# A change to a kernel

A Trainium2 kernel in raw Bass. Each change is traced through the code before it is run; then its result is given, and at the end why.

## The inputs

From the reference program:

~~~python
kernel_name = 'mk_gps_d1_gnn_r8_0906a6'
~~~

The reference program's inputs, by name, type and shape:

~~~text
x: float32 [12500, 256]
src: int32 [212500]
dst: int32 [212500]
L0_gnn_W1: float32 [256, 128]
L0_gnn_b1: float32 [128]
L0_gnn_W2: float32 [128, 256]
L0_gnn_b2: float32 [256]
L0_mix_W_qk: float32 [2, 256, 256]
L0_mix_b_qk: float32 [2, 256]
L0_mix_W_v: float32 [256, 256]
L0_mix_b_v: float32 [256]
L0_mix_gamma: float32 [256]
L0_mix_beta: float32 [256]
L0_ffn_attention_mask: float32 [8, 1, 1, 512]
L0_ffn_wr: float32 [256, 1]
L0_ffn_br: float32 [1]
L0_ffn_w1: float32 [256, 1024]
L0_ffn_b1: float32 [1024]
L0_ffn_w2: float32 [1024, 256]
L0_ffn_b2: float32 [256]
~~~

## The kernel

This version passes the check below. Parts that the changes do not touch are left out, as marked.

~~~python
import concourse.bass as bass
from concourse import mybir
from contextlib import ExitStack
import math
def gps_layer_kernel(nc, x, src, dst, W1, b1, W2, b2, W_qk, b_qk, W_v, b_v, gamma, beta, attention_mask, wr, br,
                     w1, fb1, w2, fb2, out):
    f32, bf16, i32, i16 = mybir.dt.float32, mybir.dt.bfloat16, mybir.dt.int32, mybir.dt.int16
    ALU, ACT, AX = mybir.AluOpType, mybir.ActivationFunctionType, mybir.AxisListType
    ds = bass.ds
    P = 128
    N, D = x.shape
    F = W1.shape[1]
    HID = w1.shape[1]
# ... lines 14 to 19 stand in the diff
    PAIR = 2 * HALF
    PAIRS = 4 * math.ceil(math.ceil(E / (PAIR * P)) / 4)
    SUB = 32
# ... lines 23 to 31 left out
    ROW = PAIR * P
# ... lines 33 to 36 left out
    GROUP = 14
    GROUPS = TILES // GROUP
    DEG_GROUPS = 4
    UNITS = PAIRS // UNIT // DEG_GROUPS
# ... lines 41 to 45 left out
    KSEL = max(1, int(0.5 * N)) - 1
# ... lines 47 to 53 left out
    with ctx:
        def sb(name, shape, dt=f32):
            return ctx.enter_context(nc.sbuf_tensor(name, shape, dt))
        def sem(name):
            return ctx.enter_context(nc.semaphore(name))
        table = [nc.dram_tensor(f"table{i}", [TILES * P, F], f32).ap() for i in range(2)]
        base_rows = nc.dram_tensor("base_rows", [TILES * P, D], f32).ap()
        xs = sb("xs", [P, TILES, D])
        acc = sb("acc", [P, TILES + 1, F])
# ... lines 63 to 67 left out
        ident = sb("ident", [P, P])
        rstd = sb("rstd", [P, TILES])
        nmr = sb("nmr", [P, TILES])
        dinv = sb("dinv", [P, TILES])
        wts = sb("wts", [P, TILES])
        ctl = sb("ctl", [1, PAIRS + 1, 4], i32)
        gW1 = folded[:, 0:KD * F].rearrange("p (k f) -> p k f", k=KD)
        Pmix, rest = folded[:, KD * F:KD * (F + D)].rearrange("p (k d) -> p k d", k=KD), KD * (F + D)
        gW2, crow, wrrow = (folded[:, rest + i * D:rest + (i + 1) * D] for i in range(3))
        from_base, below_base = (folded[:, rest + 3 * D + i * P:rest + 3 * D + (i + 1) * P] for i in range(2))
        b1row = sb("b1row", [P, F])
        fb2row = sb("fb2row", [P, D])
        fb1col = sb("fb1col", [P, KH])
        brcol = sb("brcol", [P, 1])
        wide = sb("wide", [1, 1], i32)
        epscol = sb("epscol", [P, 1])
        base_col = sb("base_col", [P, 2 * PAIRS])
        sm = sb("sm", [P, 64])
# ... lines 86 to 88 left out
        def carve(*dims, dt=f32, start=None):
            if start is not None:
                at[0] = start
            n = math.prod(dims)
            words = n if dt not in (bf16, i16) else n // 2
            v = arena[:, at[0]:at[0] + words]
            at[0] += words
            assert at[0] <= ARENA, at[0]
            if dt != f32:
                v = v.bitcast(dt)
            names = " ".join("abcd"[:len(dims)])
            sizes = {"abcd"[i]: dims[i] for i in range(len(dims))}
            return v if len(dims) == 1 else v.rearrange(f"p ({names}) -> p {names}", **sizes)
# ... lines 102 to 122 left out
        S_even = carve(2, HALF, P)
# ... lines 124 to 128 left out
        Wq = xn
# ... lines 130 to 140 left out
        bvrow = carve(D)
        assert at[0] <= ARENA - 2 * HALF * P
        def S_of(layer, par, h):
# ... lines 144 to 156 stand in the diff
        eq = carve(TILES)
        colsum = carve(TILES)
        BITS = 3
        CAND = (1 << BITS) - 1
        ROUNDS = [(b, min(BITS, 31 - b)) for b in range(0, 31, BITS)][::-1]
        part = carve(CAND)
        cand = carve(CAND)
# ... lines 164 to 166 left out
        before = carve(TILES)
# ... lines 168 to 191 left out
        rrow = accf[0:1, 4 * ROW:4 * ROW + 26 * PAIRS].rearrange("p (r n) -> p r n", r=13)
        low_row = rrow[:, 5, PAIRS:PAIRS + ALL_UNITS]
        low_of = carve(ALL_UNITS, start=ARENA - PAIRS)
        steps32 = carve(SUBS * TILES, start=ARENA - PAIRS - SUBS * TILES)
# ... lines 196 to 207 stand in the diff
        def h1_slot(n):
            return bank[XT_BUFS + n % H1_SLOTS][:, 0:F]
        s_tail_zero = sem("x_tail_zeroed")
        s_xtail = sem("x_tail_loaded")
# ... lines 212 to 248 left out
        s_gath = [[sem(f"gathered{h}_{k}") for k in range(HALF // 2)] for h in range(4)]
        s_S = [[sem(f"S_ready{i}_{h}") for h in range(2)] for i in range(2)]
        s_sum = [[sem(f"visit_summed{i}_{h}") for h in range(2)] for i in range(2)]
        s_fl = [[sem(f"visit_added{i}_{h}") for h in range(2)] for i in range(2)]
# ... lines 253 to 266 left out
        s_mET = sem("mix_exps_transposed")
        s_mEe = sem("mix_exps_evacuated")
        s_mG = sem("mix_sums_ready")
# ... lines 270 to 282 stand in the diff
        s_var = sem("ff_variance_ready")
        s_sd = sem("ff_deviation_ready")
        s_ln = sem("ff_ln_ready")
        s_lT = sem("ff_ln_transposed")
        s_lTe = sem("ff_lnT_evacuated")
        s_h = sem("ff_hidden_halves_ready")
        s_H = sem("ff_gelu_halves_ready")
        s_y = sem("ff_rows_ready")
        s_yb = sem("ff_rows_biased")
        s_base = sem("base_rows_ready")
        s_basew = sem("base_rows_written")
        s_wd = sem("weighted_rows_ready")
        s_part = sem("selection_partials")
        s_cnt = sem("selection_counts")
# ... lines 297 to 303 left out
        base_t = base_rows.rearrange("(t p) d -> p t d", p=P)
# ... lines 305 to 308 left out
        def bc(ap, shape):
            return ap.broadcast_to(shape)
        own_table = "the kernel's own control table holds no other"
        def within(eng, value, least, most):
            return eng.snap(nc.s_assert_within(value, least, most, skip_runtime_bounds_check_because=own_table))
        def control_words(engine_type, g, first, n):
            _, words = nc.values_load_multi_w_load_instructions(
# ... lines 316 to 318 left out
        def places(eng, word):
            return [(within(eng, (word >> (16 * h + 7)) & (P - 1), 0, TILES - 1),
                     within(eng, (word >> (16 * h)) & (P - 1), 0, P - 1)) for h in range(2)]
        def next_turns(eng, word):
            return [within(eng, (word >> (16 + 8 * h)) & (P - 1), 0, P - 1) for h in range(2)]
# ... lines 324 to 329 stand in the diff
            begin = eng.snap(begin)
            windows = [within(eng, (word >> (8 * h)) & 0xFF, 1, TILES) for h in range(2)]
            return [(begin, windows[0]), (eng.snap(begin + windows[0] + 1), windows[1])]
        @block.sync
        def _(sp):
# ... lines 335 to 343 left out
            def load_x(g):
                tiles = slice(g * GROUP, min((g + 1) * GROUP, TILES - 1))
                sp.dma_start(xs[:, tiles, :], x_tiles[:, tiles, :]).then_inc(s_x[g], 16)
# ... lines 347 to 351 left out
            sp.wait_ge(s_tail_zero, 1)
            sp.dma_start(xs[0:LAST, TILES - 1, :], x[(TILES - 1) * P:N, :]).then_inc(s_xtail, 16)
            sp.dma_start(gW2[:, :], W2).then_inc(s_small, 16)
            sp.dma_start(b1row[:, :], row(b1)).then_inc(s_small, 16)
            sp.dma_start(crow[:, :], row(b2)).then_inc(s_small, 16)
            sp.dma_start(wrrow[:, :], row(wr.rearrange("d o -> (d o)"))).then_inc(s_small, 16)
            sp.dma_start(fb2row[:, :], row(fb2)).then_inc(s_small, 16)
            sp.dma_start(brcol[:, :], row(br)).then_inc(s_small, 16)
# ... lines 360 to 365 left out
            for first, past in TABLE1_PARTS:
                sp.wait_ge(s_hAe, past)
                sp.dma_start(table_t[0][:, first:past, :], acc[:, first:past, :]).then_inc(s_tab1, 16)
            with sp.Fori(0, TILES) as t:
                sp.wait_ge(s_fin, t + 1)
                sp.dma_start(table_t[1][:, ds(t, 1), :], acc[:, ds(t, 1), :]).then_inc(s_tab2, 16)
            sp.wait_ge(s_mixed, 1)
# ... lines 373 to 389 stand in the diff
                if j in STORED_BY_ACT:
                    continue
# ... lines 392 to 406 left out
        def _(pool):
            pool.memset(dst_rows_i[0:PAIRS, EDGES_IN_LAST:ROW], PAD_NODE).then_inc(s_pad, 1)
            pool.memset(src_rows_i[0:PAIRS, EDGES_IN_LAST:ROW], 0).then_inc(s_pad, 1)
            pool.memset(xs[:, TILES - 1, :], 0.0).then_inc(s_tail_zero, 1)
            pool.memset(ident[:, :], 0.0).then_inc(s_issue, 1)
# ... lines 412 to 429 left out
            pool.tensor_scalar(q_by_lane, lanes32[:, 0:WIN * LANE], float(SUB), None, ALU.mult).then_inc(s_const, 1)
# ... lines 431 to 437 left out
            def gather_layer(layer):
                for gg in range(sets):
                    pool.wait_ge(s_idx, layer * sets + gg + 1)
                    for i in range(SETS):
                        for h in range(2):
                            pool.wait_ge(s_sum[layer][h], gg * SETS + i + 1)
# ... lines 444 to 455 left out
            pool.wait_ge(s_tab1, 16 * len(TABLE1_PARTS))
            gather_layer(0)
# ... lines 458 to 463 stand in the diff
            for e in range(2):
                for b in range(PAIR // 4):
# ... lines 466 to 469 left out
                    act.activation(to[:, :, 4 * b:4 * b + 4], view, ACT.Copy).then_inc(s_eTe, 1)
            def evacuate_x(n):
# ... lines 472 to 474 left out
                act.activation(xTA[:, n % XT_BUFS, :], bank[n % XT_BUFS][:, 0:D], ACT.Copy).then_inc(s_TAe, 1)
            def evacuate_h1(n):
# ... lines 477 to 481 left out
                act.activation(acc[:, n, :], h1_slot(n), ACT.Copy, scale=both[:, n:n + 1]).then_inc(s_hAe, 1)
            def deviations(g):
                act.wait_ge(s_mvA, g + 1)
                act.activation(rstd[:, g * GROUP:(g + 1) * GROUP], ssq, ACT.Sqrt, bias=epscol[:, 0:1],
                               scale=1.0 / D).then_inc(s_sdA, 1)
# ... lines 487 to 501 left out
            act.dma_start(Wk, W_qk[1].rearrange("(k p) e -> p k e", p=P)).then_inc(s_mz, 16)
            act.dma_start(Wv, W_v.rearrange("(k p) e -> p k e", p=P)).then_inc(s_mz, 16)
            act.dma_start(bvrow, row(b_v)).then_inc(s_mz, 16)
            def mix(t, n):
                act.wait_ge(s_mG, t + 1)
                for j in range(2):
                    tile = 2 * t + j if isinstance(t, int) else act.snap(t * 2 + j)
                    last = act.activation(xn[:, j, :], xs[:, ds(tile, 1), :].rearrange("p a d -> p (a d)"), ACT.Identity,
                                          bias=nmr[:, ds(tile, 1)], scale=rstd[:, ds(tile, 1)])
                last.then_inc(s_mxn, 1)
                act.wait_ge(s_mT, t + 1)
                act.activation(xT.rearrange("p k n -> p (k n)"), pT[:, :], ACT.Copy).then_inc(s_mTe, 1)
                act.wait_ge(s_mb, t + 1)
                act.activation(sm[:, 22:24], sm[:, 20:22], ACT.Exp)
                for k in range(KD):
                    last = act.activation(ET[:, k, 0:n], pK[:, 2 * k * P:2 * k * P + n], ACT.Exp, bias=sm[:, 24 + k:25 + k],
                                          accum_out=sm[:, 26 + k:27 + k])
                last.then_inc(s_mE, 1)
                act.wait_ge(s_mET, t + 1)
                act.activation(En.rearrange("p j k n -> p (j k n)"), pE[:, :], ACT.Copy).then_inc(s_mEe, 1)
            with act.Fori(0, TWOS - 1) as t:
# ... lines 523 to 529 stand in the diff
            act.wait_ge(s_m3, 2)
            act.activation(sm[:, 34:36], sm[:, 32:34], ACT.Sqrt, bias=epscol[:, 0:1]).then_inc(s_m2, 1)
# ... lines 532 to 559 stand in the diff
                    last = act.activation(xs[:, t, :], xs[:, t, :], ACT.Copy, scale=selw[:, t:t + 1])
                last.then_inc(s_wsel, 1)
# ... lines 562 to 565 left out
        def _(pe):
# ... lines 567 to 571 left out
            def transpose_edges(e):
                pe.wait_ge((s_rowsf, s_srcf)[e], 1)
                rows = (dst_rows, src_rows)[e]
# ... lines 575 to 729 left out
            pe.wait_ge(s_mz, 16 * 3)
            pe.sem_inc(s_mG, 1)
            def pair_of_layer_1(gg, par, mixing, last_pair=False):
# ... lines 733 to 735 left out
                _, extra = control_words(mybir.EngineType.PE, g, 1, 2)
# ... lines 737 to 750 left out
            for c in range(KD):
                for k in range(KD):
# ... lines 753 to 759 stand in the diff
                                               ident[:, :])
            last.then_inc(s_m1, 1)
# ... lines 762 to 780 left out
                    pair_of_layer_1(gg, par, False)
            for par in range(2):
# ... lines 783 to 828 stand in the diff
                g = gg * 2 + par
# ... lines 830 to 878 stand in the diff
            def link(ins):
                steps[0] += 1
                ins.then_inc(s_dve, 1)
                dve.wait_ge(s_dve, steps[0])
            dve.memset(epscol[:, :], EPS)
            dve.wait_ge(s_mean, 1)
            dve.tensor_tensor(gW1[:, :, :], gW1[:, :, :], bc(bank[4][:, 0:F].rearrange("p (a f) -> p a f", a=1), [P, KD, F]),
                              ALU.subtract).then_inc(s_w1c, 1)
# ... lines 887 to 896 left out
            def stats_of_tile(n):
                if n % GROUP == 0:
                    dve.wait_ge(s_x[n // GROUP], 16)
                if n == TILES - 1:
                    dve.wait_ge(s_xtail, 16)
                return dve.bn_stats(statsA[:, n % GROUP, :], xs[:, n, :])
            def sums_of_stats(last):
# ... lines 904 to 910 left out
                dve.sem_inc(s_mvA, 1)
            def scales_of_group(g):
# ... lines 913 to 916 left out
                dve.tensor_tensor(both[:, gs], rstd[:, gs], dinv[:, gs], ALU.mult).then_inc(s_both, 1)
# ... lines 918 to 922 left out
            m_r, done_r, one_r = rrow[:, 5, 0:PAIRS], rrow[:, 6, 0:PAIRS], rrow[:, 7, 0:PAIRS]
# ... lines 924 to 981 left out
            def control_table():
# ... lines 983 to 987 left out
                link(dve.memset(one_r, 1.0))
                link(dve.tensor_tensor(span_i, hi_r, lo_r, ALU.subtract))
# ... lines 990 to 995 stand in the diff
                link(dve.memset(flag_r, 0.0))
                link(dve.tensor_tensor(flag_r[:, 0:PAIRS + 1], rel_r[:, 1:PAIRS + 2], rel_r[:, 0:PAIRS + 1], ALU.subtract))
# ... lines 998 to 1116 left out
                def step(ins):
                    k[0] += 1
                    ins.then_inc(s_mch, 1)
                    dve.wait_ge(s_mch, t * 5 + k[0])
# ... lines 1121 to 1174 left out
            dve.wait_ge(s_mu, TWOS)
# ... lines 1176 to 1188 left out
            dve.sem_inc(s_m3, 1)
# ... lines 1190 to 1202 left out
            dve.tensor_tensor(crow[:, :], crow[:, :], pT[:, 0:D], ALU.add).then_inc(s_mixed, 1)
# ... lines 1204 to 1208 left out
            flags, = control_words(mybir.EngineType.DVE, PAIRS, 1, 1)
            tend, _ = stage(dve, flags, 0)
            dve.wait_ge(s_fl[0][1], PAIRS)
# ... lines 1212 to 1280 stand in the diff
                    dve.wait_ge(s_fl[1][1], g1)
                    build_main(1, 0, g1, 1, turns[1])
            def prepare_selection():
# ... lines 1284 to 1292 left out
            pair_of_layer_2(0)
            with dve.Fori(1, PAIRS - 1) as g:
                pair_of_layer_2(g)
# ... lines 1296 to 1316 stand in the diff
            link(dve.tensor_tensor(wts[:, TILES - 1:TILES], wts[:, TILES - 1:TILES], lower[:, LAST:LAST + 1], ALU.mult))
            link(dve.tensor_tensor(wts[:, TILES - 1:TILES], wts[:, TILES - 1:TILES], sm[:, 57:58], ALU.add))
# ... lines 1319 to 1325 stand in the diff
            link(dve.tensor_scalar(ws, wts[:, :], sm[:, 58:59], None, ALU.mult))
            link(dve.tensor_tensor(ws[:, TILES - 1:TILES], ws[:, TILES - 1:TILES], lower[:, LAST:LAST + 1], ALU.mult))
            link(dve.tensor_tensor(ws[:, TILES - 1:TILES], ws[:, TILES - 1:TILES], sm[:, 57:58], ALU.add))
            for i, (b, n) in enumerate(ROUNDS):
# ... lines 1330 to 1332 left out
                for c in range(m):
                    last = dve.tensor_scalar(reach[:, c, :], ws, cand[:, c:c + 1], 0.0, ALU.is_ge, ALU.add,
# ... lines 1335 to 1343 stand in the diff
            link(dve.tensor_scalar(key, key, sm[:, 58:59], None, ALU.mult))
            thr = key
            link(dve.tensor_scalar(gt, wts[:, :], thr, 0.0, ALU.is_gt, ALU.add, accum_out=sm[:, 51:52]))
            link(dve.memset(colsum, 0.0))
# ... lines 1348 to 1362 stand in the diff
                    last = dve.scalar_tensor_tensor(slots[i][:, j, :], xs[:, t, :], selw[:, t:t + 1],
                                                    slots[i][:, j, :], ALU.mult, ALU.add)
# ... lines 1365 to 1370 left out
            for i in range(STEPS):
                dve.wait_ge(s_tl[i], 16)
                first = selected_rows(i)
                if i == STEPS - 1:
                    first.then_inc(s_tf, 1)
# ... lines 1376 to 1380 left out
def kernel(**inputs):
# ... lines 1382 to 1386 left out
    arrays, args = {}, []
    for name in _INS:
        a = _np.ascontiguousarray(inputs[name])
        arrays[f"in_{name}_dram"] = a
        args.append(nc.dram_tensor(f"in_{name}_dram", a.shape, _mybir.dt.from_np(a.dtype), kind="ExternalInput").ap())
    for i, (shape, dtype) in enumerate(_OUTS):
        dt = _mybir.dt.from_np(_np.dtype(dtype))
        args.append(nc.dram_tensor(f"out_{i}_dram", shape, dt, kind="ExternalOutput").ap())
# ... lines 1395 to 1398 left out
~~~

## The check

Each version is built for the chip and then run in the instruction-level simulator with its race detector on. The run must end, and the outputs must be finite and agree with the reference within bounds. A version can fail by a data race, a semaphore race, a deadlock, NaN or inf, wrong values, a read of memory that it has not written, or a refusal by the build. The simulator fills memory that was never written with NaN and refuses most reads of bytes that still belong to an earlier tile. The race detector takes semaphore waits and drains, with what follows from them, as order. Queue order serves between TensorE's matmuls and transposes, except in the row-tile case below; on another engine it does not order a compute instruction's write after an earlier compute instruction's read, whatever the distance. It also counts as data races, when nothing orders them, two engines on one PSUM bank and 32-partition quadrant, reads included; two matmuls from different row tiles of one tiling mode into one bank and quadrant; and two Pool instructions in which different Q7 cores both read or both write the same 16 partitions, the cores being counted from each operand's start partition. A wait on an engine's compute instruction covers its earlier compute instructions. Most reads of SBUF or PSUM bytes last written under another tensor's name are refused, padding included.

## Change 1, to the kernel above

~~~diff
--- before.py
+++ after.py
@@ -14,6 +14,7 @@
     E = src.shape[0]
     TILES = math.ceil(N / P)
     TWOS = TILES // 2
+    LAST_TWO = TWOS - 1
     LAST = N - (TILES - 1) * P
     KD, KH = D // P, HID // P
     HALF = 8
@@ -144,13 +145,22 @@
             return (S_odd if layer == 0 and par == 1 else S_even)[:, h]
         fw1 = carve(KD, HID, start=after_S)
         fw2 = carve(KH, D)
-        xnD = gW1[:, :, :].rearrange("p k f -> p (k f)")
-        x1 = carve(D)
-        ln = carve(D)
-        base = carve(D)
-        aggs = carve(F)
-        H = carve(KH, P)
-        T3 = H[:, KH - 3:KH, :]
+        H_rows = carve(KH - 1, 2 * P)
+        aggT = H_rows[:, 0, :]
+        xsT = H_rows[:, 1:1 + KD, :]
+        ln = H_rows[:, 1 + KD:1 + 2 * KD, :]
+        lnT = H_rows[:, 1 + 2 * KD:1 + 3 * KD, :]
+        assert KH == 2 + 3 * KD and 2 * P == D
+        H_last_row = gW1[:, :, :].rearrange("p k f -> p (k f)")
+        aggs = [carve(F), b1row[:, :]]
+        xn_rows = xs[:, TILES - 2:TILES, :]
+        x_end = S_even.rearrange("p h c n -> p (h c n)")[:, 0:2 * D].rearrange("p (j d) -> p j d", j=2)
+        H_end_row = S_even.rearrange("p h c n -> p (h c n)")[:, 2 * D:2 * D + 2 * P]
+        assert 2 * D + 2 * P <= HALF * P
+        def H_of(h, two=None):
+            if h < KH - 1:
+                return H_rows[:, h, :]
+            return H_end_row if isinstance(two, int) and two == LAST_TWO else H_last_row
         ones_m = carve(P, start=0)
         lower = carve(P)
         gt = carve(TILES)
@@ -196,12 +206,15 @@
         stats = sb("stats", [P, 6])
         stats2 = sb("stats2", [P, 2, 6])
         mv = sb("mv", [P, 2])
+        mv2 = sb("mv2", [P, 2, 2])
         bank = [ctx.enter_context(nc.psum_tensor(f"bank{i}", [P, 512], f32)) for i in range(8)]
         def visit_sum(layer, par, h):
             return bank[(4, 6)[h] if layer == 0 and par == 1 else h][:, 0:F]
         pT, pK, pE, pG = bank[2], bank[3], bank[2], bank[5]
-        pY1, pY = bank[3], bank[4]
-        pH = [bank[5], bank[6]]
+        pY1, pY, pA = bank[3], [bank[4], bank[5]], bank[6]
+        pH = [bank[5], bank[6], bank[2], bank[3]]
+        pCount, pBefore, pOver = bank[0], bank[1], bank[6]
+        unused_product = bank[7][:, 2 * P:2 * P + D]
         pDeg = bank[7]
         both = wts
         ramp2 = bank[7][:, 0:2 * P]
@@ -270,13 +283,13 @@
         s_mu = sem("mix_sums_added")
         s_mch2 = sem("mix_sum_chain")
         s_mz = sem("mix_weights_loaded")
-        s_wq = sem("query_weights_loaded")
         s_m1, s_m2, s_m3 = sem("lambda_pe"), sem("lambda_evacuated"), sem("lambda_dve")
         s_mixed = sem("mixer_folded")
         s_fw = sem("ff_weights_loaded")
         s_aggs = sem("agg_scaled")
         s_dxn = sem("ff_xn_ready")
         s_dT = sem("ff_first_transposed")
+        s_routed = sem("ff_rows_routed")
         s_dTe = sem("ff_first_evacuated")
         s_y1 = sem("mixed_rows_ready")
         s_dch = sem("ff_vector_chain")
@@ -324,6 +337,11 @@
         def stage(eng, word, k):
             rel = eng.snap(word >> (8 * k))
             return within(eng, rel & 0x7F, 0, TILES - 1), eng.snap((rel >> 7) & 1)
+        def half_of_two(eng, word, k):
+            step, flag = stage(eng, word, k)
+            odd = eng.snap(step & 1)
+            two = within(eng, step >> 1, 0, TWOS - 1)
+            return two, within(eng, step - odd, 0, TILES - 2), eng.snap(flag & (1 - odd)), eng.snap(flag & odd)
         def extra_steps(eng, engine_type, g, word):
             begin = nc.values_load(ctl[0:1, ds(g, 1), 3:4].rearrange("p a c -> p (a c)"), engines=[engine_type],
                                    min_val=0, max_val=2 * (TILES + 1) * PAIRS)
@@ -373,17 +391,23 @@
             sp.dma_start(fw1, w1.rearrange("(k p) h -> p k h", p=P)).then_inc(s_fw, 16)
             sp.dma_start(fw2, w2.rearrange("(k p) d -> p k d", p=P)).then_inc(s_fw, 16)
             sp.sem_inc(s_basew, 16)
-            with sp.Fori(0, TILES) as t:
-                sp.wait_ge(s_base, t + 1)
-                sp.dma_start(base_t[:, ds(t, 1), :], base.rearrange("p (a d) -> p a d", a=1)).then_inc(s_basew, 16)
-            sp.wait_ge(s_basew, 16 * (TILES + 1))
+            with sp.Fori(0, LAST_TWO) as two:
+                sp.wait_ge(s_base, two + 1)
+                t = sp.snap(two * 2)
+                sp.dma_start(base_t[:, ds(t, 2), :], xs[:, ds(t, 2), :]).then_inc(s_basew, 16)
+            sp.wait_ge(s_tail_zero, 2)
+            sp.dma_start(x_end[:, 0, :], x[(TILES - 2) * P:(TILES - 1) * P, :]).then_inc(s_xtail, 16)
+            sp.dma_start(x_end[0:LAST, 1, :], x[(TILES - 1) * P:N, :]).then_inc(s_xtail, 16)
+            sp.wait_ge(s_base, TWOS)
+            sp.dma_start(base_t[:, TILES - 2:TILES, :], xs[:, TILES - 2:TILES, :]).then_inc(s_basew, 16)
+            sp.wait_ge(s_basew, 16 * (TWOS + 1))
             def load_base(i):
                 sp.dma_start(slots[i], base_t[:, i * HG:(i + 1) * HG, :]).then_inc(s_tl[i], 16)
             for i in range(acc_slots + 1):
                 load_base(i)
             sp.wait_ge(s_part, 1)
             load_base(acc_slots + 1)
-            sp.wait_ge(s_wd, TILES)
+            sp.wait_ge(s_wd, TWOS)
             for i in range(acc_slots + 2, SLOTS):
                 load_base(i)
             for j in range(STEPS):
@@ -458,6 +482,8 @@
             next_indices(0)
             pool.wait_ge(s_tab2, 16 * TILES)
             gather_layer(1)
+            pool.wait_ge(s_sum[1][0], PAIRS + 2)
+            pool.memset(x_end, 0.0).then_inc(s_tail_zero, 1)
         @block.scalar
         def _(act):
             act.dma_start(gW1[:, :, :], W1.rearrange("(k p) f -> p k f", p=P)).then_inc(s_w1, 16)
@@ -523,7 +549,7 @@
                 mix(t, 2 * P)
             mix(TWOS - 1, P + LAST)
             act.wait_ge(s_mG, TWOS + 1)
-            act.dma_start(Wq, W_qk[0].rearrange("(k p) e -> p k e", p=P)).then_inc(s_wq, 16)
+            act.dma_start(Wq, W_qk[0].rearrange("(k p) e -> p k e", p=P)).then_inc(s_mz, 16)
             for i, (dsts, srcs) in enumerate(((GT, pT), (WqT, pK))):
                 act.wait_ge(s_m1, i + 1)
                 act.activation(dsts.rearrange("p k d -> p (k d)"), srcs[:, :], ACT.Copy).then_inc(s_m2, 1)
@@ -532,28 +558,38 @@
             act.wait_ge(s_m1, 4)
             act.activation(Pmix[:, :, :].rearrange("p k d -> p (k d)"), pG[:, :], ACT.Copy).then_inc(s_m2, 1)
             act.wait_ge(s_mixed, 1)
-            def ff_xn(t):
-                act.activation(xnD, xs[:, ds(t, 1), :].rearrange("p a d -> p (a d)"), ACT.Identity,
-                               bias=nmr[:, ds(t, 1)], scale=rstd[:, ds(t, 1)]).then_inc(s_dxn, 1)
-            def ff_of_tile(t, following):
-                act.wait_ge(s_dT, t + 1)
-                act.activation(T3.rearrange("p k n -> p (k n)"), pT[:, 0:3 * P], ACT.Copy).then_inc(s_dTe, 1)
+            def ff_xn(t, rows):
+                for j in range(2):
+                    tile = t + j if isinstance(t, int) else act.snap(t + j)
+                    last = act.activation(xn_rows[:, j, :], rows(tile), ACT.Identity, bias=nmr[:, ds(tile, 1)],
+                                          scale=rstd[:, ds(tile, 1)])
+                last.then_inc(s_dxn, 1)
+            def x_of(tile):
+                return xs[:, ds(tile, 1), :].rearrange("p a d -> p (a d)")
+            def ff_of_two(two, following):
+                act.wait_ge(s_dT, two + 1)
+                act.activation(aggT, pA[:, 0:2 * P], ACT.Copy)
+                act.activation(xsT.rearrange("p k n -> p (k n)"), pT[:, :], ACT.Copy).then_inc(s_dTe, 1)
                 if following is not None:
-                    ff_xn(following)
-                act.wait_ge(s_var, t + 1)
-                act.activation(sm[:, 40:41], mv[:, 1:2], ACT.Sqrt, bias=epscol[:, 0:1]).then_inc(s_sd, 1)
-                act.wait_ge(s_lT, t + 1)
-                act.activation(T3[:, 0:KD, :].rearrange("p k n -> p (k n)"), pT[:, 0:D], ACT.Copy).then_inc(s_lTe, 1)
+                    ff_xn(following, x_of)
+                act.wait_ge(s_var, two + 1)
+                act.activation(sm[:, 40:42], mv2[:, :, 1], ACT.Sqrt, bias=epscol[:, 0:1]).then_inc(s_sd, 1)
+                act.wait_ge(s_lT, two + 1)
+                act.activation(lnT.rearrange("p k n -> p (k n)"), pT[:, :], ACT.Copy).then_inc(s_lTe, 1)
+                act.wait_ge(s_routed, two + 1)
                 for half in range(2):
-                    act.wait_ge(s_h, t * 2 + (half + 1))
+                    act.wait_ge(s_h, two * 2 + (half + 1))
                     for k in range(half * (KH // 2), (half + 1) * (KH // 2)):
-                        last = act.activation(H[:, k, :], pH[half][:, (k % 4) * P:(k % 4 + 1) * P],
+                        last = act.activation(H_of(k, two), pH[k // 2][:, (k % 2) * 2 * P:(k % 2 + 1) * 2 * P],
                                               ACT.Gelu_apprx_tanh, bias=fb1col[:, k:k + 1])
                     last.then_inc(s_H, 1)
-            ff_xn(0)
-            with act.Fori(0, TILES - 1) as t:
-                ff_of_tile(t, act.snap(t + 1))
-            ff_of_tile(TILES - 1, None)
+            ff_xn(0, x_of)
+            with act.Fori(0, LAST_TWO - 1) as two:
+                ff_of_two(two, act.snap(two * 2 + 2))
+            ff_of_two(LAST_TWO - 1, None)
+            act.wait_ge(s_xtail, 16 * 3)
+            ff_xn(TILES - 2, lambda tile: x_end[:, tile - (TILES - 2), :])
+            ff_of_two(LAST_TWO, None)
             act.wait_ge(s_sel, 1)
             for i in range(STEPS):
                 for t in range(i * HG + ON_DVE, (i + 1) * HG):
@@ -753,7 +789,7 @@
                     last = nc.tensor.transpose(pT[:, k * D + c * P:k * D + (c + 1) * P], Gs[:, c, k * P:(k + 1) * P],
                                                ident[:, :])
             last.then_inc(s_m1, 1)
-            pe.wait_ge(s_wq, 16)
+            pe.wait_ge(s_mz, 16 * 4)
             for c in range(KD):
                 for k in range(KD):
                     last = nc.tensor.transpose(pK[:, c * D + k * P:c * D + (k + 1) * P], Wq[:, k, c * P:(c + 1) * P],
@@ -783,46 +819,54 @@
                 pair_of_layer_1(PAIRS // 2 - 1, par, False, last_pair=(par == 1))
             pe.wait_ge(s_mixed, 1)
             pe.wait_ge(s_fw, 32)
-            def ff_1(t):
-                pe.wait_ge(s_dxn, t + 1)
-                pe.wait_ge(s_aggs, t + 1)
-                nc.tensor.transpose(pT[:, 0:P], aggs, ident[:, :])
-                for k in range(KD):
-                    last = nc.tensor.transpose(pT[:, (k + 1) * P:(k + 2) * P], xnD[:, k * P:(k + 1) * P], ident[:, :])
+            def ff_1(two):
+                pe.wait_ge(s_dxn, two + 1)
+                pe.wait_ge(s_aggs, two + 1)
+                for j in range(2):
+                    nc.tensor.transpose(pA[:, j * P:(j + 1) * P], aggs[j], ident[:, :])
+                    for k in range(KD):
+                        last = nc.tensor.transpose(pT[:, (2 * k + j) * P:(2 * k + j + 1) * P],
+                                                   xn_rows[:, j, k * P:(k + 1) * P], ident[:, :])
                 last.then_inc(s_dT, 1)
-            def ff_mixed(t):
-                pe.wait_ge(s_dTe, t + 1)
-                nc.tensor.matmul(pY1[:, 0:D], T3[:, 0, :], gW2[:, :], start=True, stop=False)
-                for k in range(KD):
-                    last = nc.tensor.matmul(pY1[:, 0:D], T3[:, k + 1, :], Pmix[:, k, :], start=False,
-                                            stop=(k == KD - 1))
+            def ff_mixed(two):
+                pe.wait_ge(s_dTe, two + 1)
+                for j in range(2):
+                    nc.tensor.matmul(pY1[:, j * D:(j + 1) * D], aggT[:, j * P:(j + 1) * P], gW2[:, :], start=True, stop=False)
+                    for k in range(KD):
+                        last = nc.tensor.matmul(pY1[:, j * D:(j + 1) * D], xsT[:, k, j * P:(j + 1) * P], Pmix[:, k, :],
+                                                start=False, stop=(k == KD - 1))
                 last.then_inc(s_y1, 1)
-            def ff_2(t):
-                pe.wait_ge(s_ln, t + 1)
-                for k in range(KD):
-                    last = nc.tensor.transpose(pT[:, k * P:(k + 1) * P], ln[:, k * P:(k + 1) * P], ident[:, :])
+            def ff_2(two):
+                pe.wait_ge(s_ln, two + 1)
+                for j in range(2):
+                    for k in range(KD):
+                        last = nc.tensor.transpose(pT[:, (2 * k + j) * P:(2 * k + j + 1) * P],
+                                                   ln[:, j, k * P:(k + 1) * P], ident[:, :])
                 last.then_inc(s_lT, 1)
-            def ff_hidden_of(t, first, past):
+            def ff_hidden_of(two, first, past):
                 if first == 0:
-                    pe.wait_ge(s_lTe, t + 1)
+                    pe.wait_ge(s_lTe, two + 1)
+                    pe.wait_ge(s_yb, two + 1)
                 for h in range(first, past):
                     for k in range(KD):
-                        last = nc.tensor.matmul(pH[h // 4][:, (h % 4) * P:(h % 4 + 1) * P],
-                                                fw1[:, k, h * P:(h + 1) * P], T3[:, k, :],
+                        last = nc.tensor.matmul(pH[h // 2][:, (h % 2) * 2 * P:(h % 2 + 1) * 2 * P],
+                                                fw1[:, k, h * P:(h + 1) * P], lnT[:, k, :],
                                                 start=(k == 0), stop=(k == KD - 1))
                     if h % (KH // 2) == KH // 2 - 1:
                         last.then_inc(s_h, 1)
-            def ff_hidden(t, half):
-                ff_hidden_of(t, half * (KH // 2), (half + 1) * (KH // 2))
-            def ff_3_of(t, first, past):
-                pe.wait_ge(s_H, t * 2 + (first // (KH // 2) + 1))
-                for h in range(first, past):
-                    last = nc.tensor.matmul(pY[:, 0:D], H[:, h, :], fw2[:, h, :], start=(h == 0), stop=(h == KH - 1))
+            def ff_hidden(two, half):
+                ff_hidden_of(two, half * (KH // 2), (half + 1) * (KH // 2))
+            def ff_3_of(two, first, past):
+                pe.wait_ge(s_H, two * 2 + (first // (KH // 2) + 1))
+                for j in range(2):
+                    for h in range(first, past):
+                        last = nc.tensor.matmul(pY[j][:, 0:D], H_of(h, two)[:, j * P:(j + 1) * P], fw2[:, h, :],
+                                                start=(h == 0), stop=(h == KH - 1))
                 if past == KH:
                     last.then_inc(s_y, 1)
-            def ff_3(t, half):
-                ff_3_of(t, half * (KH // 2), (half + 1) * (KH // 2))
-            def of_tile(flag, stage_of, *args):
+            def ff_3(two, half):
+                ff_3_of(two, half * (KH // 2), (half + 1) * (KH // 2))
+            def when(flag, stage_of, *args):
                 with pe.If(flag > 0):
                     stage_of(*args)
             def pair_of_layer_2(gg, par, last_pair=False):
@@ -830,49 +874,55 @@
                 gg1 = held(gg * 32 + (32 + 32 * (PAIRS // 2)))
                 g1 = held(g + 1)
                 flags, extra = control_words(mybir.EngineType.PE, g, 1, 2)
-                (t0, f0), (t1, f1) = (stage(pe, flags, k) for k in range(2))
+                (two0, _, begins, ends), (two1, _, _, ended) = (half_of_two(pe, flags, k) for k in range(2))
                 extra_visits(1, gg1, g, par, extra, last_pair)
                 visit(1, gg1, g1, 2 * par,
-                      {1: lambda: of_tile(f1, ff_3, t1, 0), 4: lambda: of_tile(f1, ff_3, t1, 1),
-                       6: lambda: of_tile(f0, ff_1, t0)}, last_pair)
+                      {1: lambda: when(ended, ff_hidden, two1, 0),
+                       3: lambda: (when(ended, ff_hidden, two1, 1), when(ends, ff_mixed, two0))}, last_pair)
                 visit(1, gg1, g1, 2 * par + 1,
-                      {0: lambda: of_tile(f0, ff_mixed, t0), 4: lambda: of_tile(f0, ff_2, t0),
-                       6: lambda: of_tile(f0, ff_hidden, t0, 0)}, last_pair)
-                of_tile(f0, ff_hidden, t0, 1)
+                      {1: lambda: when(ended, ff_3, two1, 0), 2: lambda: when(ends, ff_2, two0),
+                       3: lambda: (when(ended, ff_3, two1, 1), when(begins, ff_1, two0))}, last_pair)
             with pe.Fori(0, PAIRS // 2 - 1) as gg:
                 for par in range(2):
                     pair_of_layer_2(gg, par)
             for par in range(2):
                 pair_of_layer_2(PAIRS // 2 - 1, par, last_pair=(par == 1))
             flags, = control_words(mybir.EngineType.PE, PAIRS, 1, 1)
-            (tend, _), (t1, f1) = (stage(pe, flags, k) for k in range(2))
-            with pe.If(f1 > 0):
-                ff_3(t1, 0)
-                ff_3(t1, 1)
-            with pe.If(tend + 1 < TILES):
-                with pe.Fori(tend, TILES - 1) as t:
-                    ff_1(t)
-                    ff_mixed(t)
-                    ff_2(t)
-                    ff_hidden(t, 0)
-                    ff_hidden(t, 1)
-                    ff_3(t, 0)
-                    ff_3(t, 1)
-            ff_1(TILES - 1)
-            ff_mixed(TILES - 1)
-            ff_2(TILES - 1)
-            ff_hidden(TILES - 1, 0)
+            tend, _ = stage(pe, flags, 0)
+            two1, _, _, ended = half_of_two(pe, flags, 1)
+            with pe.If(ended > 0):
+                for half in range(2):
+                    ff_hidden(two1, half)
+                for half in range(2):
+                    ff_3(two1, half)
+            with pe.If(tend + 2 < TILES):
+                with pe.Fori(tend, TILES - 2) as step:
+                    two = pe.snap(step >> 1)
+                    odd = pe.snap(step & 1)
+                    with pe.If(odd > 0):
+                        ff_mixed(two)
+                        ff_2(two)
+                        for half in range(2):
+                            ff_hidden(two, half)
+                        for half in range(2):
+                            ff_3(two, half)
+                    with pe.Else():
+                        ff_1(two)
+            ff_1(LAST_TWO)
+            ff_mixed(LAST_TWO)
+            ff_2(LAST_TWO)
+            ff_hidden(LAST_TWO, 0)
             for i in range(1 + len(ROUNDS)):
                 pe.wait_ge(s_part, i + 1)
-                nc.tensor.matmul(bank[2][:, 0:CAND], ones_m, part, start=True, stop=True).then_inc(s_cnt, 1)
+                nc.tensor.matmul(pCount[:, 0:CAND], ones_m, part, start=True, stop=True).then_inc(s_cnt, 1)
                 if i < 2:
-                    ff_hidden_of(TILES - 1, KH // 2 + 2 * i, KH // 2 + 2 * i + 2)
+                    ff_hidden_of(LAST_TWO, KH // 2 + 2 * i, KH // 2 + 2 * i + 2)
                 elif i - 2 < KH // 2:
-                    ff_3_of(TILES - 1, 2 * (i - 2), 2 * (i - 2) + 2)
+                    ff_3_of(LAST_TWO, 2 * (i - 2), 2 * (i - 2) + 2)
             pe.wait_ge(s_part, 2 + len(ROUNDS))
-            nc.tensor.matmul(bank[2][:, 0:TILES], ones_m, eq, start=True, stop=True)
-            nc.tensor.matmul(bank[3][:, 0:TILES], lower, eq, start=True, stop=True)
-            nc.tensor.matmul(bank[4][:, 0:1], ones_m, sm[:, 51:52], start=True, stop=True).then_inc(s_cnt, 1)
+            nc.tensor.matmul(pCount[:, 0:TILES], ones_m, eq, start=True, stop=True)
+            nc.tensor.matmul(pBefore[:, 0:TILES], lower, eq, start=True, stop=True)
+            nc.tensor.matmul(pOver[:, 0:1], ones_m, sm[:, 51:52], start=True, stop=True).then_inc(s_cnt, 1)
         @block.vector
         def _(dve):
             steps = [0]
@@ -990,6 +1040,10 @@
                 link(dve.tensor_scalar(span_i, span_i, 7, None, ALU.arith_shift_right))
                 link(dve.tensor_scalar(cnt_r, span_i, 1.0, None, ALU.add))
                 link(dve.tensor_tensor_scan(done_r[:, ::-1], m_r[:, ::-1], m_r[:, ::-1], 1e9, ALU.min, ALU.min))
+                even_i = rrow[:, 4, 0:PAIRS].bitcast(i32)
+                link(dve.tensor_copy(even_i, done_r))
+                link(dve.tensor_scalar(even_i, even_i, P - 2, None, ALU.bitwise_and))
+                link(dve.tensor_copy(done_r, even_i))
                 link(dve.memset(rel_r, 0.0))
                 link(dve.memset(ctl[:, :, :], 0))
                 link(dve.tensor_tensor_scan(rel_r[:, 2:PAIRS + 2], one_r, done_r, 0.0, ALU.add, ALU.min))
@@ -1212,69 +1266,82 @@
             builds_of_pair(1, 0)
             with dve.Fori(tend, TILES) as t:
                 finish_layer_1(t)
+            dve.sem_inc(s_yb, 1)
             dve.wait_ge(s_tab2, 16 * TILES)
-            class Chain:
-                PER = 7
-                def __init__(self, k=0):
-                    self.k = k
-                def step(self, t, ins):
-                    self.k += 1
-                    assert self.k <= Chain.PER
+            def ff_1(t):
+                for j in range(2):
+                    tile = t + j if isinstance(t, int) else dve.snap(t + j)
+                    last = dve.tensor_scalar(aggs[j], acc[:, ds(tile, 1), :].rearrange("p a f -> p (a f)"),
+                                             dinv[:, ds(tile, 1)], None, ALU.mult)
+                last.then_inc(s_aggs, 1)
+            NORM_STEPS = 7
+            end_weights = sm[:, 46:48]
+            def ff_norm(two, t, rows=None):
+                rows = xs[:, ds(t, 2), :] if rows is None else rows
+                k = [0]
+                def step(ins):
+                    k[0] += 1
                     ins.then_inc(s_dch, 1)
-                    dve.wait_ge(s_dch, t * Chain.PER + self.k)
-            def ff_1(t, ch):
-                ch.step(t, dve.tensor_scalar(aggs, acc[:, ds(t, 1), :].rearrange("p a f -> p (a f)"), dinv[:, ds(t, 1)],
-                                             None, ALU.mult))
-                dve.sem_inc(s_aggs, 1)
-                ch.step(t, dve.tensor_tensor(x1, xs[:, ds(t, 1), :].rearrange("p a f -> p (a f)"), crow[:, :],
-                                             ALU.add))
+                    dve.wait_ge(s_dch, two * NORM_STEPS + k[0])
+                tiles = [t, t + 1] if isinstance(t, int) else [t, dve.snap(t + 1)]
+                each = [xs[:, ds(tile, 1), :].rearrange("p a d -> p (a d)") for tile in tiles]
+                dve.wait_ge(s_y1, two + 1)
+                step(dve.tensor_tensor(xs[:, ds(t, 2), :], rows, bc(crow.rearrange("p (a d) -> p a d", a=1), [P, 2, D]),
+                                       ALU.add))
+                step(dve.tensor_tensor(xs[:, ds(t, 2), :], xs[:, ds(t, 2), :],
+                                       pY1[:, :].rearrange("p (a d) -> p a d", a=2), ALU.add))
                 dve.sem_inc(s_passed, 1)
-            def ff_norm(t, ch):
-                dve.wait_ge(s_y1, t + 1)
-                ch.step(t, dve.tensor_tensor(x1, x1, pY1[:, 0:D], ALU.add))
-                ch.step(t, dve.bn_stats(stats[:, :], x1))
+                for j in range(2):
+                    last = dve.bn_stats(stats2[:, j, :], each[j])
+                step(last)
                 dve.sem_inc(s_passed, 1)
-                dve.bn_aggr(mv[:, :], stats[:, :]).then_inc(s_var, 1)
-                dve.wait_ge(s_sd, t + 1)
-                ch.step(t, dve.reciprocal(sm[:, 41:42], sm[:, 40:41]))
-                dve.tensor_scalar(ln, x1, mv[:, 0:1], sm[:, 41:42], ALU.subtract, ALU.mult).then_inc(s_ln, 1)
-            def ff_route(t, ch):
-                dve.wait_ge(s_ln, t + 1)
-                dve.wait_ge(s_basew, t * 16 + 16)
-                dve.tensor_tensor(base, x1, ln, ALU.add).then_inc(s_base, 1)
-                dve.wait_ge(s_base, t + 1)
-                ch.step(t, dve.tensor_tensor_reduce(out=x1, in0=ln, in1=wrrow[:, :], scale=1.0, scalar=0.0,
-                                                    op0=ALU.mult, op1=ALU.add, accum_out=sm[:, 42:43]))
-                ch.step(t, dve.tensor_tensor(sm[:, 43:44], sm[:, 42:43], brcol[:, :], ALU.add))
-                dve.tensor_copy(wts[:, ds(t, 1)], sm[:, 43:44])
-                assert ch.k == Chain.PER
-            def ff_3(t):
-                rows = xs[:, ds(t, 1), :].rearrange("p a f -> p (a f)")
-                dve.wait_ge(s_y, t + 1)
-                dve.tensor_tensor(rows, pY[:, 0:D], fb2row[:, :], ALU.add).then_inc(s_yb, 1)
-                dve.wait_ge(s_yb, t + 1)
-                dve.tensor_scalar(rows, rows, sm[:, 43:44], None, ALU.mult).then_inc(s_wd, 1)
-            def ff_route_and_3(t):
-                ff_route(t, Chain(Chain.PER - 2))
-                ff_3(t)
+                for j in range(2):
+                    last = dve.bn_aggr(mv2[:, j, :], stats2[:, j, :])
+                last.then_inc(s_var, 1)
+                dve.wait_ge(s_sd, two + 1)
+                step(dve.reciprocal(sm[:, 42:44], sm[:, 40:42]))
+                for j in range(2):
+                    last = dve.tensor_scalar(ln[:, j, :], each[j], mv2[:, j, 0:1], sm[:, 42 + j:43 + j], ALU.subtract, ALU.mult)
+                last.then_inc(s_ln, 1)
+                dve.wait_ge(s_ln, two + 1)
+                dve.tensor_tensor(xs[:, ds(t, 2), :], xs[:, ds(t, 2), :], ln, ALU.add).then_inc(s_base, 1)
+                for j in range(2):
+                    step(dve.tensor_tensor_reduce(out=unused_product, in0=ln[:, j, :], in1=wrrow[:, :], scale=1.0, scalar=0.0,
+                                                  op0=ALU.mult, op1=ALU.add, accum_out=sm[:, 44 + j:45 + j]))
+                dve.sem_inc(s_routed, 1)
+                assert k[0] == NORM_STEPS - 1
+                if isinstance(t, int):
+                    dve.tensor_tensor(end_weights, sm[:, 44:46], bc(brcol[:, 0:1], [P, 2]), ALU.add)
+                dve.tensor_tensor(wts[:, ds(t, 2)], sm[:, 44:46], bc(brcol[:, 0:1], [P, 2]), ALU.add).then_inc(s_dch, 1)
+            def ff_3(two, t):
+                dve.wait_ge(s_y, two + 1)
+                dve.wait_ge(s_basew, two * 16 + 32)
+                dve.wait_ge(s_dch, two * NORM_STEPS + NORM_STEPS)
+                tiles = [t, t + 1] if isinstance(t, int) else [t, dve.snap(t + 1)]
+                each = [xs[:, ds(tile, 1), :].rearrange("p a f -> p (a f)") for tile in tiles]
+                for rows, product in zip(each, pY):
+                    last = dve.tensor_tensor(rows, product[:, 0:D], fb2row[:, :], ALU.add)
+                last.then_inc(s_yb, 1)
+                dve.wait_ge(s_yb, two + 2)
+                for j, (tile, rows) in enumerate(zip(tiles, each)):
+                    weight = end_weights[:, j:j + 1] if isinstance(t, int) else wts[:, ds(tile, 1)]
+                    last = dve.tensor_scalar(rows, rows, weight, None, ALU.mult)
+                last.then_inc(s_wd, 1)
             def pair_of_layer_2(g, last=False):
                 g1, g3 = (g + 1, g + 3) if isinstance(g, int) else (dve.snap(g + 1), dve.snap(g + 3))
                 now, flags, extra = control_words(mybir.EngineType.DVE, g, 0, 3)
                 at_places, turns = places(dve, now), next_turns(dve, flags)
-                (t0, f0), (t1, f1) = (stage(dve, flags, k) for k in range(2))
-                ch = Chain()
+                (two0, t0, begins, ends), (two1, t1, _, ended) = (half_of_two(dve, flags, k) for k in range(2))
                 extra_visits(1, 0, g, at_places, extra)
-                with dve.If(f1 > 0):
-                    ff_route(t1, Chain(Chain.PER - 2))
-                with dve.If(f0 > 0):
-                    ff_1(t0, ch)
+                with dve.If(begins > 0):
+                    ff_1(t0)
+                with dve.If(ends > 0):
+                    ff_norm(two0, t0)
                 add_main(1, 0, 0, at_places[0], g3)
                 if not last:
                     build_main(1, 0, g1, 0, turns[0])
-                with dve.If(f1 > 0):
-                    ff_3(t1)
-                with dve.If(f0 > 0):
-                    ff_norm(t0, ch)
+                with dve.If(ended > 0):
+                    ff_3(two1, t1)
                 dve.wait_ge(s_fl[1][0], g1)
                 add_main(1, 0, 1, at_places[1], g3)
                 if not last:
@@ -1296,21 +1363,22 @@
             prepare_selection()
             pair_of_layer_2(PAIRS - 1, last=True)
             flags, = control_words(mybir.EngineType.DVE, PAIRS, 1, 1)
-            (tend, _), (t1, f1) = (stage(dve, flags, k) for k in range(2))
+            tend, _ = stage(dve, flags, 0)
+            two1, t1, _, ended = half_of_two(dve, flags, 1)
             dve.wait_ge(s_fl[1][1], PAIRS)
-            with dve.If(f1 > 0):
-                ff_route_and_3(t1)
-            def leftover(t, before):
-                ch = Chain()
-                ff_1(t, ch)
-                if before is not None:
-                    ff_3(before)
-                ff_norm(t, ch)
-                ff_route(t, ch)
-            leftover(tend, None)
-            with dve.If(tend + 1 < TILES):
-                with dve.Fori(tend + 1, TILES) as t:
-                    leftover(t, t - 1)
+            with dve.If(ended > 0):
+                ff_3(two1, t1)
+            with dve.If(tend + 2 < TILES):
+                with dve.Fori(tend, TILES - 2) as step:
+                    odd = dve.snap(step & 1)
+                    two, t = dve.snap(step >> 1), within(dve, step - odd, 0, TILES - 2)
+                    with dve.If(odd > 0):
+                        ff_norm(two, t)
+                        ff_3(two, t)
+                    with dve.Else():
+                        ff_1(t)
+            ff_1(TILES - 2)
+            ff_norm(LAST_TWO, TILES - 2, x_end)
             key, add_bits, rb = (sm[:, c:c + 1] for c in (52, 53, 54))
             key_i, add_i, cand_i = key.bitcast(i32), add_bits.bitcast(i32), cand.bitcast(i32)
             link(dve.memset(key_i, 0))
@@ -1319,7 +1387,7 @@
             link(dve.tensor_scalar(eq, wts[:, :], 0.0, 0.0, ALU.is_ge, ALU.add, accum_out=part[:, 0:1]))
             dve.sem_inc(s_part, 1)
             dve.wait_ge(s_cnt, 1)
-            link(dve.tensor_scalar(sm[:, 55:56], bank[2][:, 0:1], float(KSEL), None, ALU.is_ge))
+            link(dve.tensor_scalar(sm[:, 55:56], pCount[:, 0:1], float(KSEL), None, ALU.is_ge))
             link(dve.tensor_scalar(sm[:, 58:59], sm[:, 55:56], 2.0, -1.0, ALU.mult, ALU.add))
             link(dve.tensor_scalar(sm[:, 56:57], sm[:, 55:56], float(KSEL - (N - KSEL + 1)), float(N - KSEL + 1),
                                    ALU.mult, ALU.add))
@@ -1335,9 +1403,9 @@
                                              accum_out=part[:, c:c + 1])
                 last.then_inc(s_part, 1)
                 if i == KH // 2 + 3:
-                    ff_3(TILES - 1)
+                    ff_3(LAST_TWO, TILES - 2)
                 dve.wait_ge(s_cnt, i + 2)
-                link(dve.tensor_scalar(cand[:, 0:m], bank[2][:, 0:m], sm[:, 56:57], 0.0, ALU.is_ge, ALU.add,
+                link(dve.tensor_scalar(cand[:, 0:m], pCount[:, 0:m], sm[:, 56:57], 0.0, ALU.is_ge, ALU.add,
                                        accum_out=rb))
                 link(dve.tensor_scalar(add_i, rb, float(1 << b), None, ALU.mult))
                 link(dve.tensor_tensor(key_i, key_i, add_i, ALU.bitwise_or))
@@ -1348,15 +1416,15 @@
             link(dve.tensor_scalar(eq, wts[:, :], thr, None, ALU.is_equal))
             dve.sem_inc(s_part, 1)
             dve.wait_ge(s_cnt, 2 + len(ROUNDS))
-            link(dve.tensor_copy(colsum, bank[2][:, 0:TILES]))
+            link(dve.tensor_copy(colsum, pCount[:, 0:TILES]))
             link(dve.tensor_tensor_scan(before, colsum, zer, 0.0, ALU.add, ALU.add))
             link(dve.tensor_tensor(before, before, colsum, ALU.subtract))
-            link(dve.tensor_tensor(before, before, bank[3][:, 0:TILES], ALU.add))
-            link(dve.tensor_scalar(sm[:, 59:60], bank[4][:, 0:1], -1.0, float(KSEL), ALU.mult, ALU.add))
+            link(dve.tensor_tensor(before, before, pBefore[:, 0:TILES], ALU.add))
+            link(dve.tensor_scalar(sm[:, 59:60], pOver[:, 0:1], -1.0, float(KSEL), ALU.mult, ALU.add))
             link(dve.scalar_tensor_tensor(selw, before, sm[:, 59:60], eq, ALU.is_lt, ALU.mult))
             link(dve.tensor_tensor(selw, selw, gt, ALU.add))
             dve.sem_inc(s_sel, 1)
-            dve.wait_ge(s_wd, TILES)
+            dve.wait_ge(s_wd, TWOS)
             def selected_rows(i):
                 for j in range(ON_DVE):
                     t = i * HG + j
~~~

### Trace

**Step 1. Hunks in order.**
- LAST_TWO: a new constant.
- Arena: x1, ln, base, aggs, H and T3 go. H_rows (7 rows of 256) and one aggs carve come in, and the other aggs is b1row. xn_rows lies in xs[TILES-2:TILES]; x_end and H_end_row lie in S_even h=0; H_last_row lies in gW1.
- mv2 is new. Banks: pY 4,5; pA 6; pH 5,6,2,3; pCount 0; pBefore 1; pOver 6; unused_product is the upper half of 7.
- s_wq goes (merged into s_mz) and s_routed is new. half_of_two is new.
- SP: base rows are stored by twos, and x_end is loaded on s_xtail.
- Pool: memset of x_end, s_tail_zero reaches 2.
- ACT, PE and DVE: the feed-forward runs per two tiles.
- Control table: done_r is rounded down to even.
- Selection: the counts move from banks 2, 3 and 4 to pCount, pBefore and pOver (banks 0, 1 and 6), and s_wd waits for TWOS.

**Step 2. Space and shapes.** The asserts force KD=2, KH=8, D=256, and H_last_row needs KD*F=256, so F=128. The old carve was 3*256+128+1024 = 1920 words; the new one is 7*256+128 = 1920. mv2 adds 16 bytes per partition. x_end takes 512 words and H_end_row 256, within the 1024 of one half of S_even. The arena layout after these carves does not move.

**Step 3. Even rounding.** Can a two begin before both tiles are final? `P - 2` = 126 clears bit 0. The scan gives min(rel+1, done). An even step t starts only if done >= t+1, hence done >= t+2, so both tiles are final. Steps are within TILES-1, so an even done is at most TILES-2, and the last two always falls to the code after the loops. Register-valued twos therefore stop at LAST_TWO-1 and pick H_last_row on both ACT and PE; the integer LAST_TWO picks H_end_row on both. Whether rrow row 4 is free at that point stands in omitted lines.

**Step 4. tend cases.** With tend=TILES-2, both engines skip the loop and `ended` serves the prior step. With tend odd, the last step began a two, `ended` is 0 and the loop starts on the odd branch: PE does mixed, 2, hidden, 3 and DVE does norm, 3. With tend even, the loop starts with ff_1. PE and DVE match in all three.

**Step 5. Deadlock inside a pair.** DVE now runs ff_norm before add_main of h0, and it waits for s_y1. PE issues ff_mixed in visit 0 of that pair, whose S and free bank come from pair g-1. It needs s_dTe, from ff_1 of the previous pair. s_var and s_sd need only ACT, whose previous two is finished. `ff_3(two1, t1)` on DVE waits for s_y from visit 1; that visit's S h=1 was built at the end of g-1. PE's ff_hidden waits for s_yb two+1: the first is `dve.sem_inc(s_yb, 1)`, later ones come from ff_3(two-1), which gives (two-1)+2. No cycle forms.

**Step 6. H_rows overlay.** aggT is row 0, xsT 1-2, ln 3-4, lnT 5-6. Gelu half 0 writes rows 0-3. Does DVE still read ln row 3 in tensor_tensor_reduce? `act.wait_ge(s_routed, two + 1)` follows both waited reductions. PE's ln reads precede s_lT. Gelu half 1 writes 4-6 while lnT lives in 5-6, but it waits for s_h two*2+2, after every hidden matmul. The next aggT write waits for s_dT, whose transposes are issued after ff_3 of the previous two in every path, also where ended and begins share visit 1 slot 3.

**Step 7. Banks.** pH[0] and pY[1] share bank 5: ff_3 half 0 waits for s_H two*2+1, after the gelus of banks 5 and 6; the next hidden waits for s_yb, after DVE's read. pH[2] is pT: lTe precedes hidden. pH[3] is pY1: DVE's read precedes s_ln. pA in bank 6 is written after s_H of both halves and read before s_dTe. Each accumulation group closes before another start in its bank; pY[0] and pY[1] are separate banks, so the long interleaved groups do not clear each other's bits. The Trainium skill's PSUM page says that first_mm clears the bank's bits, which makes this separation matter. unused_product is an fp32 VectorE write into bank 7, which is legal; its neighbour ramp2 has no other engine's reader in the printed feed-forward code.

**Step 8. xs reuse.** xn_rows destroys x of the last two tiles after s_mixed. ff_xn(following) overwrites xn_rows after s_dT, so PE has read them. Following tiles still hold raw x, as their ff_norm comes later. For the last two, ACT waits for s_xtail 48 = 16 + 2*16 and reads x_end; DVE reads x_end after s_y1, which follows from that. Its write into xs[TILES-2:] comes after PE's transposes.

**Step 9. x_end in S_even.** Pool waits for s_sum[1][0] >= PAIRS+2. DVE's wait for pair g is g+3, so the last pair's is PAIRS+2: PE has finished S h=0. SP waits for s_tail_zero 2 before loading. Rows past LAST stay zero. H_end_row is written only by ACT, after s_h.

**Step 10. Base stores.** s_basew starts at 16; store two ends at 16*two+32, the value ff_3 waits for before overwriting xs. Can two stores mix increments? DVE's norm(two+1) comes after ff_3(two) in all paths, so store two has landed first. The final wait of 16*(TWOS+1) is right.

**Step 11. DVE chain.** Steps: two adds, bn_stats, reciprocal, two reductions = 6, then wts makes 7; the assert holds. bn_aggr is covered by s_var and s_sd. The next two's first wait, (two+1)*7+1, covers the wts read of sm 44:46. end_weights precedes wts and is covered by the seventh increment. The s_tab2 wait separates finish_layer_1 from the write of b1row as aggs.

**Step 12. Selection tail.** PE does hidden 4-5 and 6-7 at i=0,1 and ff_3 pieces at i=2..5; s_y comes at i=5. DVE asks for it in round 7, having received count 8. pCount and pBefore reuse visit banks that DVE has already read; pOver in bank 6 is written after ff_3 waited for s_H.

**Step 13. Base slots.** Does a slot loaded before the last gelu finish cover H_end_row or wrrow? The slot definitions are in omitted lines. H_last_row in gW1 is avoided for the last two, and SP still gates slot acc_slots+1 on s_part and the rest on s_wd. This cannot be closed further.

**Step 14. Weighing.** No printed line gives a fault. Residual risks are the hidden slot layout over S_even, rrow row 4 and the visit slot keys 2 and 3. The riskiest new access is x_end over S_even, closed by `pool.wait_ge(s_sum[1][0], PAIRS + 2)` with the s_tail_zero and s_xtail waits. The forecast is that it passes.

Verdict before the run: it passes the check (chance of passing: 75 in 100).

### Result

The version passed the check. It also gave the right result on a Trainium2 chip.

## Why change 1 passed

A near version produced NaN or inf:

~~~text
NonfiniteError: xs has 10253 nonfinite elements, 31.2896728515625%
~~~

From that version to this one:

~~~diff
--- before.py
+++ after.py
@@ -1276,4 +1276,5 @@
                 last.then_inc(s_aggs, 1)
             NORM_STEPS = 7
+            end_weights = sm[:, 46:48]
             def ff_norm(two, t, rows=None):
                 rows = xs[:, ds(t, 2), :] if rows is None else rows
@@ -1310,4 +1311,6 @@
                 dve.sem_inc(s_routed, 1)
                 assert k[0] == NORM_STEPS - 1
+                if isinstance(t, int):
+                    dve.tensor_tensor(end_weights, sm[:, 44:46], bc(brcol[:, 0:1], [P, 2]), ALU.add)
                 dve.tensor_tensor(wts[:, ds(t, 2)], sm[:, 44:46], bc(brcol[:, 0:1], [P, 2]), ALU.add).then_inc(s_dch, 1)
             def ff_3(two, t):
@@ -1321,6 +1324,7 @@
                 last.then_inc(s_yb, 1)
                 dve.wait_ge(s_yb, two + 2)
-                for tile, rows in zip(tiles, each):
-                    last = dve.tensor_scalar(rows, rows, wts[:, ds(tile, 1)], None, ALU.mult)
+                for j, (tile, rows) in enumerate(zip(tiles, each)):
+                    weight = end_weights[:, j:j + 1] if isinstance(t, int) else wts[:, ds(tile, 1)]
+                    last = dve.tensor_scalar(rows, rows, weight, None, ALU.mult)
                 last.then_inc(s_wd, 1)
             def pair_of_layer_2(g, last=False):
~~~

The place most easily broken is the weighting of the last two tiles. `ff_3(LAST_TWO, TILES - 2)` runs inside the selection rounds, when `i == KH // 2 + 3`. Before the rounds, DVE has already rewritten column `TILES - 1` of `wts`: it is multiplied by `lower[:, LAST:LAST + 1]`, then `sm[:, 57:58]` is added. Wherever the mask is not one, or the added value is not zero, that column then no longer holds the routing weights.

This version takes the weights from `end_weights`, that is `sm[:, 46:48]`, filled in `ff_norm` before the masking. The kernel before the change was protected in the same way, by reading `sm[:, 43:44]`.

The near version read `wts[:, ds(tile, 1)]` there. Its message counts 10253 elements as 31.2896728515625%, which makes the checked operand 32768 = 128 × 256 elements, one tile of `xs`. That fits `tensor_scalar(rows, rows, weight, ...)` on the last tile, with a huge fill value in the masked lanes overflowing many products. The fill is likely very large; the line that sets it is left out, and the message names neither the instruction nor the tile.

The deciding rule comes from the code: a late reader needs the value from before an in-place rewrite. The semaphores order these accesses correctly either way.

The trace in hindsight. The forecast was right. The decisive access was only half examined: step 11 says `end_weights precedes wts` and closes its ordering, but never asks why a copy exists. Step 12 places `ff_3` in round 7, yet does not set it against the masking of `wts` before the rounds. Step 14 names x_end as the riskiest access instead. Recounted: 7·256 + 128 = 1920 words, seven chain steps, count 8 before round 7, and `s_xtail` 48 all hold. Steps 3, 9 and 13 lean on left-out lines (rrow row 4, the wait in `add_main`, the slot layout); the pass settles these doubts for the simulator, and the chip run gave the right result.

To carry over. When a per-tile scalar is moved into an array that a later phase masks in place, check each reader deferred into that phase for the value it sees, as well as for its ordering.
